# A change to a kernel

A Trainium2 kernel in raw Bass. Each change is traced through the code before it is run; then its result is given, and at the end why.

## The inputs

From the reference program:

~~~python
kernel_name = 'mk_decoder_preln_d1_seqx_r4_39f440'
~~~

The reference program's inputs, by name, type and shape:

~~~text
x: float32 [16, 128, 256]
ctx_1024: float32 [16, 128, 256]
L0_attn_W_qkv: float32 [256, 768]
L0_attn_W_proj: float32 [256, 256]
L0_attn_b_proj: float32 [256]
L0_attn_lambda_q1: float32 [8]
L0_attn_lambda_k1: float32 [8]
L0_attn_lambda_q2: float32 [8]
L0_attn_lambda_k2: float32 [8]
L0_attn_subln_w: float32 [16]
L0_xattn_Wq: float32 [256, 256]
L0_xattn_bq: float32 [256]
L0_xattn_Wk: float32 [256, 256]
L0_xattn_bk: float32 [256]
L0_xattn_Wv: float32 [256, 256]
L0_xattn_bv: float32 [256]
L0_xattn_Wf: float32 [256, 256]
L0_xattn_bf: float32 [256]
L0_ffn_router_w: float32 [256, 16]
L0_ffn_expert_bias: float32 [16]
L0_ffn_shared_w1: float32 [1, 256, 1024]
L0_ffn_shared_w2: float32 [1, 256, 1024]
L0_ffn_shared_w3: float32 [1, 1024, 256]
L0_ffn_routed_w1: float32 [16, 256, 256]
L0_ffn_routed_w2: float32 [16, 256, 256]
L0_ffn_routed_w3: float32 [16, 256, 256]
~~~

## The kernel

This version passes the check below. Parts that the changes do not touch are left out, as marked.

~~~python
from contextlib import ExitStack
import numpy as np
import concourse.bass as bass
from concourse import mybir
ALU = mybir.AluOpType
ACT = mybir.ActivationFunctionType
F32 = mybir.dt.float32
BF16 = mybir.dt.bfloat16
I32 = mybir.dt.int32
U32 = mybir.dt.uint32
AX_X = mybir.AxisListType.X
ds = bass.ds
P = 128
NB, D = 16, 256
T = NB * P
KT = D // P
H, HD = 16, 8
VD = 2 * HD
VP = 32
LAMBDA_INIT = 0.8 - 0.6 * float(np.exp(-0.3 * 12))
EPS = 1e-5
FLT_MAX = float(np.finfo(np.float32).max)
SQ_MAX = (FLT_MAX / VD) ** 0.5 * (1 - 2.0 ** -20)
SUM_MAX = FLT_MAX / VD ** 2
TEMPERATURE = 8.0
NE, RH, SH = 16, 256, 1024
NT = (2 * T + NE * (P - 1)) // P
ZT, EL = 4, 4
CB = 4
NC = NB // CB
CT = CB * P
PAIRS = [(0, 0), (1, 1), (0, 1), (1, 0), (2, 0), (0, 2)]
PARTS_AT = (((0, 1), (2, 0), (2, 2)), ((0, 2), (2, 1)), ((0, 0), (2, 3)))
Q_RUNS = [1, 1, 0]
K_RUNS = [0, 1, 2]
HU = H // 2
MU = 2 * HU
MG = P // 2
PIECES = len(Q_RUNS) + len(K_RUNS)
FETCHES = 2 * PIECES
STORES = 7
UNITS, LEAD = 3, 3
STEPS = 2 * NB
CS = 2 * CB
KQ = len(PAIRS) * HD
KM = KQ + 3
FS = SH // P
WARM = 36
ROUTED_WITH_UP = (0, 0, 2, 2, 2, 3, 3, 2)
W = D + 2
TWO_ONES = float(np.array([0x3F803F80], np.uint32).view(np.float32)[0])
PROJECTED = 3
TURN_AT = (0, 0)
QK_AT = ((1, 0), (2, 0), (3, 0), (4, 0))
VALUES_AT = {2: ((8, 0), (8, 1)), 3: ((16, 0), (16, 1))}
LIFT_AT = (5, 0)
WF_AT, A_AT, B_AT, M_AT = (5, 0), (6, 0), (7, 0), (7, 1)
CTX_AT = {0: (9, 1), 1: (11, 1), 2: (17, 0), 3: (24, 0)}
KEYS_AT = {0: ((10, 0), (10, 1)), 1: ((12, 0), (12, 1)), 2: ((18, 1), (19, 0)), 3: ((24, 1), (25, 0))}
KEYS_IN = {0: (6, 7), 1: (6, 7), 2: (7, 7), 3: (6, 7)}
U_AT = {0: ((14, 1), (15, 0)), 1: ((21, 1), (22, 0))}
OUT_AT = {0: ((13, 0), (13, 1)), 1: ((22, 1), (23, 0)), 2: ((29, 1), (30, 0))}
CLIP_AT = {0: 8, 1: 16, 2: 24}
SQUARE_AT = {0: (9, 1), 1: (17, 1), 2: (25, 0)}
SUM_AT = {0: (10, 0), 1: (18, 0), 2: (25, 1)}
ROOT_AT = {0: ((10, 1), (11, 1)), 1: ((19, 0), (19, 1)), 2: ((26, 0), (26, 1))}
NORM_AT = {0: (12, 0), 1: (20, 0), 2: (27, 1)}
OT_AT = {0: (12, 1), 1: (21, 0), 2: (28, 0)}
ADD_AT = {0: (14, 0), 1: (23, 1), 2: (30, 1)}
STATS_AT = {0: (14, 1), 1: (24, 0), 2: (31, 0)}
SCALE_AT = {0: 15, 1: 24, 2: 31}
NORMAL_AT = {0: (15, 1), 1: (25, 0)}
ROWS_AT = {0: (17, 1), 1: (26, 0)}
SCORES_AT = {0: (18, 0), 1: (26, 1)}
MAX_AT = {0: (18, 1), 1: (27, 0)}
EXP_AT = {0: (19, 0), 1: (27, 1)}
TURN_P_AT = {0: (19, 1), 1: (28, 0)}
WEIGH_AT = {0: (20, 0), 1: (28, 1)}
FO_AT = {0: (20, 1), 1: (29, 0)}
CONTEXT_AT = {0: 17, 1: 27}
CTX_LOAD_AT = {0: 4, 1: 8, 2: 12, 3: 16}
INSIDE = 2
PART_OF = (0, 1, 0, 2)
class Own:
    def __init__(self, eng, sem):
        self.eng, self.sem, self.n = eng, sem, 0
    def mark(self, ins):
        ins.then_inc(self.sem, 1)
        self.n += 1
    def settle(self):
        self.eng.wait_ge(self.sem, self.n)
def decoder_layer(nc, x, ctx_1024, W_qkv, W_proj, b_proj, lq1, lk1, lq2, lk2, subln_w,
# ... lines 93 to 95 left out
    with es:
        def sem(name):
            return es.enter_context(nc.semaphore(name))
        ps = es.enter_context(nc.psum_tensor("ps", [P, 8, 512], F32))
        arena = es.enter_context(nc.sbuf_tensor("arena", [P, 53200], F32))
        BASE = 16512
        def at(offset, name, shape, dt=F32):
            return nc.alloc_sbuf_tensor_at(name, shape, dt, offset=BASE + offset)
        class Shelf:
            def __init__(self, offset, end):
                self.offset, self.end = offset, end
            def put(self, name, shape, dt=F32):
                size = int(np.prod(shape[1:])) * (2 if dt is BF16 else 4)
                tile = at(self.offset, name, shape, dt)
                self.offset += -(-size // 32) * 32
                assert self.offset <= self.end, (name, self.offset, self.end)
                return tile
        X = at(0, "X", [P, NB, D])
# ... lines 114 to 129 left out
            def __init__(self, name):
                self.st = small.put("st" + name, [P, CB, 6])
                self.mv = small.put("mv" + name, [P, CB, 2])
                self.y = small.put("y" + name, [P, CB])
                self.stated = sem("ln_stated" + name)
                self.eps_added = sem("ln_eps_added" + name)
                self.scaled = sem("ln_scaled" + name)
                self.normed = sem("ln_normed" + name)
                self.turned = sem("ln_turned" + name)
                self.put = sem("ln_xT_put" + name)
# ... lines 140 to 151 left out
        OT = steps_.put("OT", [P, 2, 512])
# ... lines 153 to 163 left out
        A_T = at(139264, "A_T", [P, KT, D])
        M_T = at(141312, "M_T", [P, KT, D])
# ... lines 166 to 175 left out
        U = at(160768, "U", [P, NB, D])
# ... lines 177 to 180 left out
        xT3 = [at(o, f"xT3_{c}", [P, KT, CT]) for c, o in enumerate((36864, 40960, 133120, 129024))]
        hTs = at(45056, "hTs", [P, FS, CT])
        sil = at(137216, "sil", [P, 2, CT])
        XN = at(110592, "XN", [P, NB, W])
# ... lines 185 to 197 left out
        before = routing.put("before", [P, NB + 1, NE])
# ... lines 199 to 216 left out
        V = Own(nc.vector, sem("vector_order"))
        G = Own(nc.gpsimd, sem("gpsimd_order"))
# ... lines 219 to 245 left out
        logits_made, logits_put, sigmoided = sem("logits_made"), sem("logits_put"), sem("sigmoided")
        gates_in, ups_made, silued, gated, down_made, shared_added = (
            sem(n) for n in ("gates_in", "ups_made", "silued", "gated", "down_made", "shared_added"))
        router_consts, chosen_both, ranked, slotted, experts_known = (
            sem(n) for n in ("router_consts", "chosen_both", "ranked", "slotted", "experts_known"))
# ... lines 251 to 253 left out
        r_turned, xt_put, r_raised, r_acted, r_gated, r_flipped, ht_put, r_lowered, y_put = (
            sem(n) for n in ("r_turned", "xt_put", "r_raised", "r_acted", "r_gated", "r_flipped", "ht_put", "r_lowered",
                             "y_put"))
        rows_back = [sem(f"rows_back{c}") for c in range(NC)]
        rows_known, spare_made = sem("rows_known"), sem("spare_made")
        routed_added, out_stored = sem("routed_added"), sem("out_stored")
        LATER = 16 * (3 + 2 + 4 + 16 + 4)
        def rows(t, c):
            return t[:, c * CB:(c + 1) * CB]
        def batch(s):
            return s // CS * CB + s % CB
        def parts_of(q, part_):
            return mpart[:, q, 0:6 * HU].rearrange("p (m i a h) -> p i a m h", m=2, i=3, a=2)[:, part_, :, :, :]
        def attn_of(c):
            return Ob[:, c * CB:(c + 1) * CB, :, :, :, :].rearrange("p b a k i d -> p (b a k i) d")
        def wide(v):
            return v[:, :].unsqueeze(1).to_broadcast([P, NB, NE])
        def per_token(v):
            return v.unsqueeze(2).to_broadcast([P, NB, NE])
        def flat(v):
            return v[:, :, :].rearrange("p j e -> p (j e)")
        def qk_bank(c, f):
            return f if c < 2 else 6 + f % 2
        def scores_bank(n):
            return n % 2 * 2 if n < 2 * LEAD else 0
        def xT_of(c):
            return xT_2 if c == 2 else xT
        def tensor_program():
            t = nc.tensor
            def turn(N, n, bank, tile):
                for j in range(CB):
                    t.wait_ge(N.normed, CB * n + j + 1)
                    for k in range(KT):
                        lo = (j % 2 * KT + k) * P
                        r = t.transpose(ps[:, bank + j // 2, lo:lo + P], tile[:, j, k * P:(k + 1) * P], ident[:, :])
                    if j % 2:
                        r.then_inc(N.turned, 1)
            def qk(c, f):
                t.wait_ge(norm.put, 2 * (c + 1))
                if c == 1:
                    t.wait_ge(rests, f + 1)
                if c == 2 and f == 0:
                    t.wait_ge(vt_put, 4)
                if c >= 2 and f >= 2:
                    t.wait_ge(rests, 4 * c + f - 1)
                for k in range(KT):
                    r = t.matmul(ps[:, qk_bank(c, f), :], Wqk[:, k, f, :, :].rearrange("p d m -> p (d m)"), xT_of(c)[:, k, :],
                                 start=(k == 0), stop=(k == KT - 1))
                r.then_inc(qk_made, 1)
            def values(c, i):
                if c == 1:
                    t.wait_ge(vt_put, i + 1)
                if c == 2:
                    t.wait_ge((b_put, m_put_)[i], (2, 1)[i])
                if c == 3:
                    t.wait_ge(u_put, i + 1)
                for j in (2 * i, 2 * i + 1):
                    for k in range(KT):
                        r = t.matmul(ps[:, 6 + i, j % 2 * D:(j % 2 + 1) * D], xT_of(c)[:, k, j * P:(j + 1) * P], Wv_[:, k, :],
                                     start=(k == 0), stop=(k == KT - 1))
                r.then_inc(v_made, 1)
# ... lines 315 to 329 left out
            def turn_max(s):
                t.wait_ge(parted, s + 1)
                if s:
                    t.wait_ge(m_copied, s)
                t.transpose(ps[:, 5, 0:P // 2].bitcast(BF16), mpart[:, s % 4, :], identb[:, :]).then_inc(m_turned, 1)
            def exps(s, a):
# ... lines 336 to 338 left out
                if n:
                    t.wait_ge(exped, n)
                else:
                    t.wait_ge(maxed, 2 * LEAD)
                for h in range(4):
# ... lines 344 to 361 left out
            def turn_wf():
                t.wait_ge(later_in, LATER)
                t.wait_ge(rests, 4 * 3 + 3)
                for e in range(KT):
                    for k in range(KT):
                        r = t.transpose(ps[:, 6, k * D + e * P:k * D + (e + 1) * P],
                                        Wraw[:, 3, e, k * P:(k + 1) * P], ident[:, :])
                r.then_inc(wf_turned, 1)
            def multiply_a():
                t.wait_ge(lifted, 1)
                t.wait_ge(rests, 4 * NC)
                for k in range(KT):
                    for e in range(KT):
                        r = t.matmul(ps[:, 7, k * D:(k + 1) * D], Wraw[:, 1, e, k * P:(k + 1) * P], Wraw[:, 0, e, :],
                                     start=(e == 0), stop=(e == KT - 1))
                r.then_inc(a_made, 1)
            def multiply_biases():
                t.wait_ge(wf_put, 1)
                for e in range(KT):
                    for k in range(KT):
                        r = t.matmul(ps[:, 6, e:e + 1], Wraw[:, 0, k, e * P:(e + 1) * P], bk_c[:, k:k + 1],
                                     start=(k == 0), stop=(k == KT - 1))
                for e in range(KT):
                    r = t.matmul(ps[:, 6, D:2 * D], bv_x[:, e, :], WfT[:, e, :], start=(e == 0), stop=(e == KT - 1))
                r.then_inc(b_made, 1)
            def multiply_m():
                t.wait_ge(a_put, 1)
                for k in range(KT):
                    for e in range(KT):
                        r = t.matmul(ps[:, 7, k * D:(k + 1) * D], Wraw[:, 2, e, k * P:(k + 1) * P], WfT[:, e, :],
                                     start=(e == 0), stop=(e == KT - 1))
                r.then_inc(m_made, 1)
# ... lines 394 to 409 left out
            def project_keys(c, e, bank):
                t.wait_ge(cT_put, 2 * (c + 1))
                if c == 2 and e:
                    t.wait_ge(kT_put, KT * 2 + 1)
                for k in range(KT):
                    r = t.matmul(ps[:, bank, :], A_T[:, k, e * P:(e + 1) * P], cT[c % 2][:, k, :],
                                 start=(k == 0), stop=(k == KT - 1))
                r.then_inc(keys_made, 1)
# ... lines 418 to 496 left out
            def route_logits(c):
                t.wait_ge(norm3.put, 2 * (c + 1))
                if c == 1:
                    t.wait_ge(norm.put, 2 * (NC + c + 3))
                for j in range(CB):
                    for k in range(KT):
                        r = t.matmul(ps[:, 4, j * NE:(j + 1) * NE], xT3[c][:, k, j * P:(j + 1) * P], Wr[:, k, :],
                                     start=(k == 0), stop=(k == KT - 1))
                r.then_inc(logits_made, 1)
            def up(c, f):
                n = FS * c + f
                if f == 0:
                    t.wait_ge(norm3.put, 2 * (c + 1))
                for i, w in enumerate((W1s, W2s)):
                    if n:
                        t.wait_ge((silued, gated)[i], n)
                    for k in range(KT):
                        r = t.matmul(ps[:, i, :], w[:, k, f * P:(f + 1) * P], xT3[c][:, k, :],
                                     start=(k == 0), stop=(k == KT - 1))
                    r.then_inc((gates_in, ups_made)[i], 1)
            def down(c, j):
                n = CB * c + j
                if j == 0:
                    t.wait_ge(gated, FS * (c + 1))
                if n >= 2:
                    t.wait_ge(shared_added, n - 1)
                for f in range(FS):
                    r = t.matmul(ps[:, 2 + j % 2, 0:D], hTs[:, f, j * P:(j + 1) * P], W3s[:, f, :],
                                 start=(f == 0), stop=(f == FS - 1))
                r.then_inc(down_made, 1)
            def cross_scores(c):
                t.wait_ge(norm.put, 2 * (NC + c + 1))
                t.wait_ge(kT_put, 2 * (c + 1))
                for j in range(CB):
                    for k in range(KT):
                        r = t.matmul(ps[:, 6, j * P:(j + 1) * P], xT[:, k, j * P:(j + 1) * P],
                                     kT[:, c, k, j * P:(j + 1) * P], start=(k == 0), stop=(k == KT - 1))
                r.then_inc(s_made, 1)
            def turn_p(c):
                t.wait_ge(p_exped, c + 1)
                for j in range(CB):
                    r = t.transpose(ps[:, 7, j * P:(j + 1) * P], pr_[:, j, :], ident[:, :])
                r.then_inc(p_turned, 1)
            def weigh_values(c):
                t.wait_ge(pT_put, c + 1)
                t.wait_ge(u_put, 2 * (c + 1))
                for j in range(CB):
                    r = t.matmul(ps[:, 6 + j // 2, j % 2 * D:(j % 2 + 1) * D], pT[:, j, :], U[:, c * CB + j, :],
                                 start=True, stop=True)
                    if j % 2:
                        r.then_inc(f_made, 1)
            def turn_x(n):
                p = n % 2
                t.wait_ge(fetched[p], 16 * (n // 2 + 1))
                if n >= 2:
                    t.wait_ge(xt_put, n - 1)
                for k in range(KT):
                    r = t.transpose(ps[:, p, k * P:(k + 1) * P], xg[:, p, k * P:(k + 1) * P], ident[:, :])
                r.then_inc(r_turned, 1)
            def raise_(n):
                p = n % 2
                e = t.value_load(expert_of[0:1, n:n + 1], min_val=0, max_val=NE - 1)
                t.wait_ge(xt_put, n + 1)
                if n >= 2:
                    t.wait_ge(r_gated, n - 1)
                for k in range(KT):
                    r = t.matmul(ps[:, 2 + p, :], xt[:, p, k, :], W12[:, ds(e, 1), k, :].rearrange("p o f -> p (o f)"),
                                 start=(k == 0), stop=(k == KT - 1))
                r.then_inc(r_raised, 1)
            def flip(n):
                p = n % 2
                t.wait_ge(r_gated, n + 1)
                if n >= 2:
                    t.wait_ge(ht_put, n - 1)
                for k in range(KT):
                    r = t.transpose(ps[:, 4 + p, k * P:(k + 1) * P], sa[:, p, k * P:(k + 1) * P], ident[:, :])
                r.then_inc(r_flipped, 1)
            def lower(n):
                p = n % 2
                e = t.value_load(expert_of[0:1, n:n + 1], min_val=0, max_val=NE - 1)
                t.wait_ge(ht_put, n + 1)
                if n >= 2:
                    t.wait_ge(y_put, n - 1)
                for k in range(KT):
                    r = t.matmul(ps[:, 6 + p, 0:D], ht[:, p, k, :], W3[:, ds(e, 1), k, :].rearrange("p o f -> p (o f)"),
                                 start=(k == 0), stop=(k == KT - 1))
                r.then_inc(r_lowered, 1)
# ... lines 584 to 630 left out
            turn(norm3, 0, 4, rows(XN, 0))
            up(0, 0)
            route_logits(0)
            t.wait_ge(u_put, 2 * 3)
            turn_p(2)
            up(0, 1)
            for i in range(2):
                project_values(NC - 1, i, 2 + i)
            weigh_values(2)
            for i in range(2):
                project_o(NC - 1, i, 4 + i)
            up(0, 2)
            t.wait_ge(x_added, 2 * NC)
            turn(norm3, 1, 4, rows(XN, 1))
            up(0, 3)
            t.wait_ge(norm3.put, 4)
            turn(norm, NC + 3, 4, xn)
            t.wait_ge(fo_put, CB * 3)
            up(0, 4)
            cross_scores(3)
            route_logits(1)
            up(0, 5)
            turn_p(3)
            up(0, 6)
            t.wait_ge(logits_put, 2)
            turn(norm3, 2, 4, rows(XN, 2))
            up(0, 7)
            t.wait_ge(u_put, 2 * NC)
            down(0, 0)
            weigh_values(3)
            route_logits(2)
            for j in range(1, CB):
                down(0, j)
            up(1, 0)
            up(1, 1)
            t.wait_ge(logits_put, NC - 1)
            turn(norm3, NC - 1, 4, rows(XN, NC - 1))
            up(1, 2)
            route_logits(NC - 1)
            for f in (3, 4, 5):
                up(1, f)
            t.wait_ge(chosen_both, 1)
            t.wait_ge(router_consts, 1)
            t.matmul(ps[:, 6, 0:NB * NE], earlier[:, :], flat(both), start=True, stop=False)
            t.matmul(ps[:, 6, 0:NB * NE], ones[:, :], before[:, 0:NB, :].rearrange("p b e -> p (b e)"),
                     start=False, stop=True)
            t.matmul(ps[:, 7, 0:NE], ones[:, :], before[:, NB, :], start=True, stop=True).then_inc(ranked, 1)
            for f in (6, 7):
                up(1, f)
            for j in range(CB):
                down(1, j)
            for f in range(FS):
                up(2, f)
            for j in range(CB):
                down(2, j)
            t.wait_ge(experts_known, 1)
            t.wait_ge(slotted, 1)
            t.wait_ge(routed_in, 16 * 3 * (NE // EL))
            t.wait_ge(shared_added, CB * (NC - 1))
            turn_x(0)
            turn_x(1)
            raise_(0)
            turn_x(2)
            raise_(1)
            flip(0)
            for n in range(NT - 1):
                if n + 3 < NT:
                    turn_x(n + 3)
                if n + 2 < NT:
                    raise_(n + 2)
                flip(n + 1)
                lower(n)
            lower(NT - 1)
            t.wait_ge(y_put, NT)
            for f in range(FS):
                up(NC - 1, f)
            for j in range(CB):
                down(NC - 1, j)
        def vector_program():
            v = nc.vector
            def stats(N, n, c):
                for j in range(CB):
                    r = v.bn_stats(N.st[:, j, :], X[:, c * CB + j, :])
                V.mark(r)
                V.settle()
                for j in range(CB):
                    r = v.bn_aggr(N.mv[:, j, :], N.st[:, j, :])
                r.then_inc(N.stated, 1)
            def normalize(N, n, c, tile):
                v.wait_ge(N.scaled, n + 1)
                if n:
                    v.wait_ge(N.turned, 2 * n)
                for j in range(CB):
                    v.tensor_scalar(tile[:, j, 0:D], X[:, c * CB + j, :], N.mv[:, j, 0:1], N.y[:, j:j + 1],
                                    ALU.subtract, ALU.mult).then_inc(N.normed, 1)
            def step(ins):
                V.mark(ins)
                V.settle()
            def subtract_first(c, f):
                n = 4 * c + f
                v.wait_ge(firsts, n + 1)
                if n >= 2:
                    v.wait_ge(thirds, n - 1)
                v.tensor_tensor(rest[:, f % 2, :], ps[:, qk_bank(c, f), :], part[PART_OF[c]][:, 0, f, :], ALU.subtract).then_inc(rests, 1)
            def take_second(c, f):
                v.wait_ge(rests, 4 * c + f + 1)
                if c == 2 and f == 0:
                    v.wait_ge(parts_stored[0], 16 * STORES)
                v.tensor_copy(part[PART_OF[c]][:, 1, f, :], rest[:, f % 2, :]).then_inc(seconds, 1)
            def split(c):
                for f in range(4):
                    subtract_first(c, f)
                    take_second(c, f)
                    if f == 1:
                        normalize(norm, c + 1, c + 1, xn)
            def max_of(s, a):
                if a == 0 and s >= 4:
                    v.wait_ge(parted, s - 3)
                v.wait_ge(scored, 2 * s + a + 1)
                b = scores_bank(2 * s + a)
                v.tensor_reduce(nmax[:, s % 4, a, :, :], ps[:, b:b + 2, :].rearrange("p m (h t) -> p m h t", h=4),
                                AX_X, ALU.max, negate=True).then_inc(maxed, 1)
            def turn_o(s):
                v.wait_ge(pv_done, 2 * s + 2)
                if s >= 2:
                    v.wait_ge(combined, s - 1)
                v.transpose(OT[:, s % 2, :], ps[:, 4, :]).then_inc(o_turned, 1)
            def invert(s):
                v.wait_ge(o_turned, s + 1)
                v.reciprocal(rden[:, s % 2, :, :],
                             OT[:, s % 2, :].rearrange("p (a k d) -> p a k d", a=4, k=4)[:, :, :, VD]).then_inc(inverted, 1)
            def prepare_weights():
                v.wait_ge(later_in, LATER)
                for i in range(2):
                    r = v.tensor_tensor(lam[:, 2 * i, :], lam[:, 2 * i, :], lam[:, 2 * i + 1, :], ALU.mult)
                V.mark(r)
                V.settle()
                for i in range(2):
                    r = v.tensor_reduce(lw[:, i:i + 1], lam[:, 2 * i, :], AX_X, ALU.add)
                r.then_inc(lam_summed, 1)
                v.tensor_scalar(Wp[:, :, :], Wp[:, :, :], sub_c[:, 0:1], 1.0 - LAMBDA_INIT,
                                ALU.mult, ALU.mult).then_inc(wp_made, 1)
            def make_lambda():
                v.wait_ge(lam_exped, 1)
                V.mark(v.tensor_tensor(lw[:, 4:5], lw[:, 3:4], lw[:, 2:3], ALU.subtract))
                V.settle()
                v.tensor_scalar(neg_lam[:, :], lw[:, 4:5], -LAMBDA_INIT, None, ALU.add).then_inc(lam_made, 1)
            def lift_queries():
                V.mark(v.tensor_reduce(lift[:, :], Wraw[:, 0, :, :], AX_X, ALU.add))
                V.settle()
                V.mark(v.tensor_tensor(lift[:, :], bq_c[:, :], lift[:, :], ALU.subtract))
                V.settle()
                V.mark(v.tensor_scalar(lift[:, :], lift[:, :], 1.0 / D, None, ALU.mult))
                V.settle()
                v.tensor_copy(bv_x[:, :, :], bv_c[:, :].unsqueeze(2).to_broadcast([P, KT, P]))
                for e in range(KT):
                    r = v.tensor_scalar(Wraw[:, 0, e, :], Wraw[:, 0, e, :], lift[:, e:e + 1], None, ALU.add)
                r.then_inc(lifted, 1)
            def put_biases():
                v.wait_ge(b_made, 1)
                v.tensor_copy(kb_c[:, :], ps[:, 6, 0:KT]).then_inc(b_put, 1)
                v.tensor_tensor(bf_b[:, :], ps[:, 6, D:2 * D], bf_b[:, :], ALU.add).then_inc(b_put, 1)
            def sum_o(c):
                v.wait_ge(o_squared, c + 1)
                r = v.tensor_reduce(va[:, :], sq[:, :, :], AX_X, ALU.add)
                r.then_inc(o_summed, 1)
                v.wait_ge(o_summed, c + 1)
                v.tensor_scalar(fits[:, :], va[:, :], SUM_MAX, None, ALU.is_le)
                V.mark(v.tensor_scalar(va[:, :], va[:, :], SUM_MAX, float(VD), ALU.min, ALU.mult))
            def start_root(y, w):
                yi = y.bitcast(I32)
                V.settle()
                step(v.tensor_scalar(w, w, EPS, None, ALU.add))
                step(v.tensor_scalar(yi, w.bitcast(I32), 1, None, ALU.logical_shift_right))
                step(v.tensor_scalar(yi, yi, -1.0, float(0x5F3759DF), ALU.mult, ALU.add))
            def improve_root(y, w):
                step(v.tensor_tensor(newton[:, :], y, y, ALU.mult))
                step(v.scalar_tensor_tensor(newton[:, :], newton[:, :], -0.5, w, ALU.mult, ALU.mult))
                step(v.scalar_tensor_tensor(y, newton[:, :], 1.5, y, ALU.add, ALU.mult))
            def root_o(part_):
                if part_ == 0:
                    start_root(yo_[:, :], va[:, :])
                    improve_root(yo_[:, :], va[:, :])
                else:
                    improve_root(yo_[:, :], va[:, :])
                    improve_root(yo_[:, :], va[:, :])
                    step(v.tensor_tensor(yo_[:, :], yo_[:, :], fits[:, :], ALU.mult))
            def norm_o(c):
                step(v.tensor_tensor(attn_of(c), attn_of(c), yo_[:, :].unsqueeze(2).to_broadcast([P, 64, VD]), ALU.mult))
            def turn_attn(c):
                V.settle()
                if c >= 2:
                    v.wait_ge(o_made, 2 * (c - 1))
                v.transpose(oT[:, c % 2, :, :, :].rearrange("p b a t -> p (b a t)"),
                            attn_of(c).rearrange("p b d -> p (b d)")).then_inc(o_normed, 1)
            def add_o(c, bank):
                v.wait_ge(bp_added, CB * (c + 1))
                for i in range(2):
                    v.wait_ge(o_made, 2 * c + i + 1)
                    xi = X[:, c * CB + 2 * i:c * CB + 2 * i + 2, :]
                    v.tensor_tensor(xi, ps[:, bank + i, :].rearrange("p (j d) -> p j d", j=2), xi, ALU.add).then_inc(x_added, 1)
# ... lines 832 to 859 left out
            def max_cross(c):
                v.wait_ge(s_made, c + 1)
                V.mark(v.tensor_reduce(nm[:, :], ps[:, 6, :].rearrange("p (j t) -> p j t", j=CB), AX_X, ALU.max, negate=True))
                V.settle()
                v.tensor_scalar(nm[:, :], nm[:, :], 1.0 / TEMPERATURE, None, ALU.mult).then_inc(nm_made, 1)
            def put_logits(c):
                v.wait_ge(logits_made, c + 1)
                v.tensor_copy(score[:, c * CB:(c + 1) * CB, :].rearrange("p j e -> p (j e)"),
                              ps[:, 4, 0:CB * NE]).then_inc(logits_put, 1)
            def put_fo(c):
                v.wait_ge(p_exped, c + 1)
                if c == 1:
                    v.wait_ge(ctx_added, CB)
                V.mark(v.reciprocal(den[:, :], den[:, :]))
                V.settle()
                for j in range(CB):
                    v.wait_ge(f_made, 2 * c + j // 2 + 1)
                    v.scalar_tensor_tensor(fo[c % 2][:, j, :], ps[:, 6 + j // 2, j % 2 * D:(j % 2 + 1) * D], den[:, j:j + 1],
                                           bf_b[:, :], ALU.mult, ALU.add).then_inc(fo_put, 1)
            def add_cross(c):
                v.wait_ge(ctx_added, CB * (c + 1))
                for i in range(2):
                    v.wait_ge(gelued, 2 * c + i + 1)
                    xi = X[:, c * CB + 2 * i:c * CB + 2 * i + 2, :]
                    v.tensor_tensor(xi, xi, fo[c % 2][:, 2 * i:2 * i + 2, :], ALU.add).then_inc(x_done, 1)
            def gate_up(c, f):
                n = FS * c + f
                v.wait_ge(silued, n + 1)
                v.wait_ge(ups_made, n + 1)
                if c and f == 0:
                    v.wait_ge(down_made, CB * c)
                v.tensor_tensor(hTs[:, f, :], sil[:, f % 2, :], ps[:, 1, :], ALU.mult).then_inc(gated, 1)
            def add_shared(c, j):
                v.wait_ge(down_made, CB * c + j + 1)
                xj = X[:, c * CB + j, :]
                v.tensor_tensor(xj, ps[:, 2 + j % 2, 0:D], xj, ALU.add).then_inc(shared_added, 1)
            def choose(chosen):
                step(v.tensor_reduce(top[:, :], sel[:, :, :], AX_X, ALU.max))
                step(v.tensor_tensor(eq[:, :, :], sel[:, :, :], per_token(top[:, :]), ALU.is_equal))
                step(v.tensor_tensor(eq[:, :, :], eq[:, :, :], wide(back), ALU.mult))
                step(v.tensor_reduce(top[:, :], eq[:, :, :], AX_X, ALU.max))
                step(v.tensor_tensor(chosen[:, :, :], eq[:, :, :], per_token(top[:, :]), ALU.is_equal))
            def route():
                v.wait_ge(router_consts, 1)
                v.wait_ge(sigmoided, 1)
                step(v.tensor_tensor(sel[:, :, :], score[:, :, :], wide(eb), ALU.add))
                choose(first)
                step(v.scalar_tensor_tensor(flat(sel), flat(first), -3.0e38, flat(sel), ALU.mult, ALU.add))
                gate_up(1, 3)
                choose(second)
                step(v.tensor_tensor(both[:, :, :], first[:, :, :], second[:, :, :], ALU.add))
                step(v.memset(before[:, 0, :], 0.0))
                for b in range(NB):
                    if b == 1:
                        gate_up(1, 4)
                    if b == 9:
                        gate_up(1, 5)
                    r = v.tensor_tensor(before[:, b + 1, :], before[:, b, :], both[:, b, :], ALU.add)
                    if b < NB - 1:
# ... lines 919 to 922 left out
                step(v.tensor_scalar(tiles_i[:, :], tiles_i[:, :], 7, None, ALU.logical_shift_right))
                gate_up(1, 6)
                step(v.tensor_copy(tiles[:, :], tiles_i[:, :]))
                step(v.tensor_scalar(e_less[:, :, :], e_less[:, :, :], 0.0, None, ALU.is_gt))
                step(v.tensor_tensor(e_less[:, :, :], e_less[:, :, :], tiles[:, :].unsqueeze(1).to_broadcast([P, NE, NE]),
                                     ALU.mult))
                step(v.tensor_reduce(first_tile[:, :], e_less[:, :, :], AX_X, ALU.add))
                step(v.tensor_tensor(end_tile[:, :], first_tile[:, :], tiles[:, :], ALU.add))
                step(v.tensor_scalar(first_tile[:, :], first_tile[:, :], float(P), None, ALU.mult))
                step(v.tensor_tensor(slot[:, :, :], ps[:, 6, 0:NB * NE].rearrange("p (b e) -> p b e", b=NB),
                                     wide(first_tile), ALU.add))
                gate_up(1, 7)
                for i, chosen in enumerate((first, second)):
                    step(v.tensor_tensor(eq[:, :, :], slot[:, :, :], chosen[:, :, :], ALU.mult))
                    step(v.tensor_reduce(top[:, :], eq[:, :, :], AX_X, ALU.add))
                    r = v.tensor_copy(slot_i[:, i, :], top[:, :])
# ... lines 939 to 941 left out
                for i, chosen in enumerate((first, second)):
                    v.wait_ge(slotted, 1)
                    step(v.tensor_tensor(eq[:, :, :], score[:, :, :], chosen[:, :, :], ALU.mult))
                    step(v.tensor_reduce(gate[:, i, :], eq[:, :, :], AX_X, ALU.add))
                add_shared(1, 0)
# ... lines 947 to 950 left out
            def gate_routed(n):
                p = n % 2
                v.wait_ge(r_acted, n + 1)
                v.tensor_tensor(sa[:, p, :], sa[:, p, :], ps[:, 2 + p, RH:2 * RH], ALU.mult).then_inc(r_gated, 1)
            def put_y(n):
                p = n % 2
                v.wait_ge(r_lowered, n + 1)
                if n >= 2:
                    v.wait_ge(stored[p], 16 * (n // 2))
                v.tensor_copy(yo[:, p, :], ps[:, 6 + p, 0:D]).then_inc(y_put, 1)
            def add_routed(b):
                v.scalar_tensor_tensor(X[:, b, :], yg[:, b, 0, :], gate[:, 0, b:b + 1], X[:, b, :],
                                       ALU.mult, ALU.add).then_inc(routed_added, 1)
                v.wait_ge(routed_added, 2 * b + 1)
                v.scalar_tensor_tensor(X[:, b, :], yg[:, b, 1, :], gate[:, 1, b:b + 1], X[:, b, :],
                                       ALU.mult, ALU.add).then_inc(routed_added, 1)
            v.memset(zero[:, :], 0.0)
            v.memset(minus_half[:, :], -0.5).then_inc(filled, 1)
# ... lines 969 to 1024 left out
            root_o(0)
            gate_up(0, 0)
            root_o(1)
            put_logits(0)
            norm_o(NC - 1)
            turn_attn(NC - 1)
            gate_up(0, 1)
            normalize(norm3, 1, 1, rows(XN, 1))
            put_fo(2)
            add_o(NC - 1, 4)
            v.wait_ge(x_added, 2 * NC)
            stats(norm, NC + 3, 3)
            gate_up(0, 2)
            normalize(norm, NC + 3, 3, xn)
            gate_up(0, 3)
            add_cross(2)
            v.wait_ge(x_done, 6)
            stats(norm3, 2, 2)
            gate_up(0, 4)
            max_cross(3)
            put_logits(1)
            normalize(norm3, 2, 2, rows(XN, 2))
            gate_up(0, 5)
            gate_up(0, 6)
            gate_up(0, 7)
            put_fo(3)
            put_logits(2)
# ... lines 1052 to 1054 left out
            stats(norm3, 3, 3)
            add_shared(0, 1)
            add_shared(0, 2)
            normalize(norm3, 3, 3, rows(XN, 3))
            add_shared(0, 3)
            for f in range(3):
                gate_up(1, f)
            put_logits(NC - 1)
            route()
            for j in range(1, CB):
                add_shared(1, j)
            for f in range(FS):
                gate_up(2, f)
            for j in range(CB):
                add_shared(2, j)
            v.wait_ge(experts_known, 1)
            gate_routed(0)
            gate_routed(1)
            for n in range(NT):
                if n + 2 < NT:
                    gate_routed(n + 2)
                put_y(n)
            b = 0
            for f in range(FS):
                gate_up(NC - 1, f)
                for _ in range(ROUTED_WITH_UP[f]):
                    if b % CB == 0:
                        v.wait_ge(rows_back[b // CB], 16)
                    if b == 0:
                        v.wait_ge(shared_added, CB * (NC - 1))
                    add_routed(b)
                    b += 1
            for j in range(CB):
                if b < NB:
                    add_routed(b)
                    b += 1
                v.wait_ge(routed_added, 2 * ((NC - 1) * CB + j + 1))
                add_shared(NC - 1, j)
        def scalar_program():
            a = nc.scalar
            def fill(tile, value, made):
                nothing = ident[:, 0:1]
                if len(tile.shape) == 3:
                    nothing = nothing.unsqueeze(2)
                a.activation(tile, nothing.to_broadcast(list(tile.shape)), ACT.Copy, scale=0.0,
                             bias=value).then_inc(made, 1)
            def put_turned(N, n, bank, tile, plus=0.0):
                for i in range(2):
                    a.wait_ge(N.turned, 2 * n + i + 1)
                    a.activation(tile[:, :, 2 * i * P:2 * (i + 1) * P].rearrange("p k (j t) -> p k j t", j=2),
                                 ps[:, bank + i, :].rearrange("p (j k t) -> p k j t", j=2, k=KT),
                                 ACT.Copy, bias=plus).then_inc(N.put, 1)
            def put_first(c, f):
                a.wait_ge(qk_made, 4 * c + f + 1)
                if c == 2 and f == 0:
                    a.wait_ge(parts_stored[0], 16 * STORES)
                a.activation(part[PART_OF[c]][:, 0, f, :], ps[:, qk_bank(c, f), :], ACT.Copy).then_inc(firsts, 1)
            def put_second(c, f):
                a.wait_ge(rests, 4 * c + f + 1)
                a.activation(part[PART_OF[c]][:, 1, f, :], rest[:, f % 2, :], ACT.Copy).then_inc(seconds, 1)
            def put_values(c, i):
                if c == 0 and i == 0:
                    a.wait_ge(v_ones, 1)
                if c >= 2:
                    a.wait_ge(pv_done, 2 * CS * (c - 1))
                a.wait_ge(v_made, 2 * c + i + 1)
                a.activation(Vp[:, c % 2, 2 * i:2 * i + 2, :, 0:VD],
                             ps[:, 6 + i, :].rearrange("p (j h d) -> p j h d", j=2, h=H), ACT.Copy).then_inc(vt_put, 1)
            def copy_max(s):
                a.wait_ge(m_turned, s + 1)
                if s >= 4:
                    a.wait_ge(m_put[s % 4], 32 * (s // 4))
                a.activation(mT[:, s % 4, :], ps[:, 5, 0:P // 2].bitcast(BF16), ACT.Copy).then_inc(m_copied, 1)
            def exp(s, a_):
                n = 4 * (s % 2) + 2 * a_
                a.wait_ge(s_done, 2 * s + a_ + 1)
                if s >= 2:
                    a.wait_ge(pv_done, 2 * (s - 2) + a_ + 1)
                a.activation(prob[:, n:n + 2, :], ps[:, 2:4, :], ACT.Exp, scale=HD ** -0.5).then_inc(exped, 1)
            def square_o(c):
                a.wait_ge(o_clipped, c + 1)
                a.activation(sq[:, :, :], sq[:, :, :], ACT.Square, scale=1.0 / VD).then_inc(o_squared, 1)
            def put_weights(tile, bank, made, put):
                a.wait_ge(made, 1)
                a.activation(tile[:, :, :], ps[:, bank, :].rearrange("p (k e) -> p k e", k=KT), ACT.Copy).then_inc(put, 1)
            def put_context(c, bank):
                for i in range(2):
                    a.wait_ge(ctx_turned, 2 * c + i + 1)
                    a.activation(cT[c % 2][:, :, 2 * i * P:2 * (i + 1) * P].rearrange("p k (j t) -> p k j t", j=2),
                                 ps[:, bank + i, :].rearrange("p (j k t) -> p k j t", j=2, k=KT), ACT.Copy).then_inc(cT_put, 1)
            def put_keys(c, e, bank):
                a.wait_ge(keys_made, KT * c + e + 1)
                if c == 0 and e == 0:
                    a.wait_ge(parts_stored[2], 16 * STORES)
                if c == 3 and e == 0:
                    a.wait_ge(thirds, 4 * NC)
                a.activation(kT[:, c, e, :], ps[:, bank, :], ACT.Identity, bias=kb_c[:, e:e + 1]).then_inc(kT_put, 1)
            def put_u(c, i, bank):
                a.wait_ge(vals_made, 2 * c + i + 1)
                a.wait_ge(o_normed, c + 1)
                a.activation(U[:, c * CB + 2 * i:c * CB + 2 * i + 2, :], ps[:, bank, :].rearrange("p (j d) -> p j d", j=2),
                             ACT.Copy).then_inc(u_put, 1)
# ... lines 1157 to 1193 left out
            def exp_cross(c):
                a.wait_ge(nm_made, c + 1)
                for j in range(CB):
                    r = a.activation(pr_[:, j, :], ps[:, 6, j * P:(j + 1) * P], ACT.Exp, scale=1.0 / TEMPERATURE,
                                     bias=nm[:, j:j + 1], accum_out=den[:, j:j + 1])
                r.then_inc(p_exped, 1)
            def put_p(c):
                a.wait_ge(p_turned, c + 1)
                a.activation(pT[:, :, :].rearrange("p b t -> p (b t)"), ps[:, 7, :], ACT.Copy).then_inc(pT_put, 1)
            def gelu(c):
                a.wait_ge(fo_put, CB * (c + 1))
                for i in range(2):
                    a.activation(fo[c % 2][:, 2 * i:2 * i + 2, :], fo[c % 2][:, 2 * i:2 * i + 2, :], ACT.Gelu).then_inc(gelued, 1)
            def silu_up(c, f):
                n = FS * c + f
                a.wait_ge(gates_in, n + 1)
                if n >= 2:
                    a.wait_ge(gated, n - 1)
                a.activation(sil[:, f % 2, :], ps[:, 0, :], ACT.Silu).then_inc(silued, 1)
            def put_x(n):
                p = n % 2
                a.wait_ge(r_turned, n + 1)
                if n >= 2:
                    a.wait_ge(r_raised, n - 1)
                a.activation(xt[:, p, :, :].rearrange("p k t -> p (k t)"), ps[:, p, 0:D], ACT.Copy).then_inc(xt_put, 1)
            def act_routed(n):
                p = n % 2
                a.wait_ge(r_raised, n + 1)
                if n >= 2:
                    a.wait_ge(r_flipped, n - 1)
                a.activation(sa[:, p, :], ps[:, 2 + p, 0:RH], ACT.Silu).then_inc(r_acted, 1)
            def put_h(n):
                p = n % 2
                a.wait_ge(r_flipped, n + 1)
                if n >= 2:
                    a.wait_ge(r_lowered, n - 1)
                a.activation(ht[:, p, :, :].rearrange("p k t -> p (k t)"), ps[:, 4 + p, 0:D], ACT.Copy).then_inc(ht_put, 1)
# ... lines 1231 to 1261 left out
            exp_cross(2)
            put_turned(norm3, 0, 4, xT3[0])
            silu_up(0, 0)
            put_p(2)
            silu_up(0, 1)
            for i in range(2):
                put_u(NC - 1, i, 2 + i)
            silu_up(0, 2)
            put_turned(norm3, 1, 4, xT3[1])
            gelu(2)
            silu_up(0, 3)
            put_turned(norm, NC + 3, 4, xT, 1.0)
            silu_up(0, 4)
            exp_cross(3)
            silu_up(0, 5)
            put_p(3)
            silu_up(0, 6)
            put_turned(norm3, 2, 4, xT3[2])
            silu_up(0, 7)
            gelu(3)
            silu_up(1, 0)
            silu_up(1, 1)
            put_turned(norm3, NC - 1, 4, xT3[NC - 1])
            silu_up(1, 2)
            a.wait_ge(logits_put, NC)
            a.activation(score[:, :, :], score[:, :, :], ACT.Sigmoid).then_inc(sigmoided, 1)
            for f in range(3, FS):
                silu_up(1, f)
            for f in range(FS):
                silu_up(2, f)
            a.wait_ge(experts_known, 1)
            put_x(0)
            put_x(1)
            act_routed(0)
            put_x(2)
            act_routed(1)
            put_h(0)
            for n in range(NT - 1):
                if n + 3 < NT:
                    put_x(n + 3)
                if n + 2 < NT:
                    act_routed(n + 2)
                put_h(n + 1)
            for f in range(FS):
                silu_up(NC - 1, f)
        def gpsimd_program():
            g = nc.gpsimd
            def scale(N, n):
                g.wait_ge(N.stated, n + 1)
                g.tensor_scalar(N.y[:, :], N.mv[:, :, 1], EPS, None, ALU.add).then_inc(N.eps_added, 1)
                g.wait_ge(N.eps_added, n + 1)
                g.tensor_tensor(N.y[:, :], N.y[:, :], minus_half[:, :], ALU.pow).then_inc(N.scaled, 1)
            def add_bias(b):
                g.tensor_tensor(X[:, b, :], X[:, b, :], bp_b[:, :], ALU.add).then_inc(bp_added, 1)
            def put_third(c, f):
                g.wait_ge(seconds, 4 * c + f + 1)
                if c == 2 and f == 0:
                    g.wait_ge(parts_stored[0], 16 * STORES)
                g.tensor_tensor(part[PART_OF[c]][:, 2, f, :], rest[:, f % 2, :], part[PART_OF[c]][:, 1, f, :], ALU.subtract).then_inc(thirds, 1)
            def split_max(s):
                q = s % 4
                g.wait_ge(maxed, 2 * s + 2)
                if s >= 4:
                    g.wait_ge(m_turned, s - 3)
                g.tensor_copy(parts_of(q, 0), nmax[:, q, :, :, :]).then_inc(chained, 1)
                g.wait_ge(chained, 3 * s + 1)
                g.tensor_tensor(mrest[:, q, :, :, :], nmax[:, q, :, :, :], parts_of(q, 0), ALU.subtract).then_inc(chained, 1)
                g.wait_ge(chained, 3 * s + 2)
                g.tensor_copy(parts_of(q, 1), mrest[:, q, :, :, :]).then_inc(chained, 1)
                g.wait_ge(chained, 3 * s + 3)
                g.tensor_tensor(parts_of(q, 2), mrest[:, q, :, :, :], parts_of(q, 1), ALU.subtract).then_inc(parted, 1)
            def combine(s):
# ... lines 1334 to 1337 left out
                if s == 0:
                    g.wait_ge(lam_made, 1)
                g.tensor_scalar(rd[:, :, 1, :], rd[:, :, 1, :], neg_lam[:, 0:1], None, ALU.mult).then_inc(weighed, 1)
                g.wait_ge(weighed, 2 * s + 1)
                for m in range(2):
                    r = g.tensor_tensor(o12[:, m, :, :].rearrange("p a (k d) -> p a k d", k=4), o[:, :, m, :, 0:VD],
                                        rd[:, :, m, :].unsqueeze(3).to_broadcast([P, 2, 4, VD]), ALU.mult)
                r.then_inc(weighed, 1)
                g.wait_ge(weighed, 2 * s + 2)
# ... lines 1347 to 1351 left out
            def clip_o(c):
                g.wait_ge(combined, CS * (c + 1))
                if c:
                    g.wait_ge(o_summed, c)
                g.tensor_scalar(sq[:, :, :], attn_of(c), SQ_MAX * VD, -SQ_MAX * VD, ALU.min, ALU.max).then_inc(o_clipped, 1)
            def know_rows(n):
                p = n % 2
                g.wait_ge(fetched[p], 16 * (n // 2 + 1))
                g.tensor_copy(goes_to[:, n:n + 1], xg[:, p, D:D + 1]).then_inc(rows_known, 1)
            def put_rows(n):
                p = n % 2
                g.wait_ge(y_put, n + 1)
                g.wait_ge(rows_known, n + 1)
                g.indirect_dma_start(
                    out=y_rows, out_offset=bass.IndirectOffsetOnAxis(ap=goes_to[:, n:n + 1].bitcast(U32), axis=0),
                    in_=yo[:, p, :], in_offset=None).then_inc(stored[p], 16)
            def add_context(b):
                if b % CB == 0:
                    g.wait_ge(norm.normed, CB * NC + b + CB)
                g.tensor_tensor(X[:, b, :], X[:, b, :], Cx[:, b, :], ALU.add).then_inc(ctx_added, 1)
# ... lines 1372 to 1457 left out
        def sync_program():
# ... lines 1459 to 1463 left out
            def later(dst, src):
                q.dma_start(dst, src).then_inc(later_in, 16)
            def row(w, n):
                return w.rearrange("(o n) -> o n", o=1).to_broadcast([P, n])
            def store_part(c, i):
                q.wait_ge((firsts, seconds, thirds)[i], 4 * (c + 1))
                for f0, at_ in PARTS_AT[i]:
                    q.dma_start(qk_parts[c, f0:f0 + 2, at_, :, :, :].rearrange("f d m t -> (d m) f t"),
                                part[PART_OF[c]][:, i, f0:f0 + 2, :]).then_inc(parts_stored[c], 16)
# ... lines 1473 to 1486 left out
            def put_max(s):
                u, lo = s // CB % UNITS, s % CB * P
                q.wait_ge(m_copied, s + 1)
                for m in range(2):
                    q.dma_start(Qp[u][MG * m + KQ:MG * m + KM, :, lo:lo + P],
                                mT[3 * HU * m:3 * HU * (m + 1), s % 4, :]).then_inc(m_put[s % 4], 16)
            def fetch_context(c):
                q.dma_start(rows(Cx, c), rows(cv, c)).then_inc(ctx_in[c], 16)
            def zero_slots(n):
                z = min(ZT, NT - n)
                q.dma_start(x_slots[n * P:(n + z) * P, 0:D].rearrange("(n p) d -> p n d", p=P),
                            zero[:, :].unsqueeze(1).to_broadcast([P, z, D])).then_inc(zeroed, 16)
            def fetch_x(n):
                p = n % 2
                if n >= 2:
                    q.wait_ge(r_turned, n - 1)
                    q.wait_ge(rows_known, n - 1)
                q.dma_start(xg[:, p, :], x_slots[n * P:(n + 1) * P, :]).then_inc(fetched[p], 16)
            def put_out(c):
                q.wait_ge(routed_added, 2 * CB * (c + 1))
                q.dma_start(rows(ov, c), rows(X, c)).then_inc(out_stored, 16)
# ... lines 1508 to 1588 left out
            for c in range(NC):
                q.dma_start(rows(yg, c), yv[:, c * CB:(c + 1) * CB, :, :]).then_inc(rows_back[c], 16)
            for c in range(NC - 1):
                put_out(c)
# ... lines 1593 to 1601 left out
_INS = ['x', 'ctx_1024', 'L0_attn_W_qkv', 'L0_attn_W_proj', 'L0_attn_b_proj', 'L0_attn_lambda_q1',
# ... lines 1603 to 1606 left out
def scratch(nc):
    return [nc.dram_tensor("qk_parts", (NC, 4, 4, HD, MU, CT), BF16, kind="Internal").ap(),
            nc.dram_tensor("x_slots", (NT * P, W), F32, kind="Internal").ap(),
            nc.dram_tensor("y_rows", (2 * T + 1 + NT * P, D), F32, kind="Internal").ap()]
def kernel(**inputs):
# ... lines 1612 to 1615 left out
    for name in _INS:
        a = np.ascontiguousarray(inputs[name])
        arrays[f"in_{name}_dram"] = a
        args.append(nc.dram_tensor(f"in_{name}_dram", a.shape, F32, kind="ExternalInput").ap())
    args.append(nc.dram_tensor("out_0_dram", (NB, P, D), F32, kind="ExternalOutput").ap())
# ... lines 1621 to 1625 left out
~~~

## The check

Each version is built for the chip and then run in the instruction-level simulator with its race detector on. The run must end, and the outputs must be finite and agree with the reference within bounds. A version can fail by a data race, a semaphore race, a deadlock, NaN or inf, wrong values, a read of memory that it has not written, or a refusal by the build. The simulator fills memory that was never written with NaN and refuses most reads of bytes that still belong to an earlier tile.

## Change 1, to the kernel above

~~~diff
--- before.py
+++ after.py
@@ -46,7 +46,8 @@
 KM = KQ + 3
 FS = SH // P
 WARM = 36
-ROUTED_WITH_UP = (0, 0, 2, 2, 2, 3, 3, 2)
+AHEAD = 2
+ROUTED_WITH_UP = (0, 0, 0, 0, 2, 3, 4, 3)
 W = D + 2
 TWO_ONES = float(np.array([0x3F803F80], np.uint32).view(np.float32)[0])
 PROJECTED = 3
@@ -276,6 +277,8 @@
             return f if c < 2 else 6 + f % 2
         def scores_bank(n):
             return n % 2 * 2 if n < 2 * LEAD else 0
+        def up_bank(c, f):
+            return 4 if c == NC - 1 and f < AHEAD else 0
         def xT_of(c):
             return xT_2 if c == 2 else xT
         def tensor_program():
@@ -511,7 +514,7 @@
                     if n:
                         t.wait_ge((silued, gated)[i], n)
                     for k in range(KT):
-                        r = t.matmul(ps[:, i, :], w[:, k, f * P:(f + 1) * P], xT3[c][:, k, :],
+                        r = t.matmul(ps[:, up_bank(c, f) + i, :], w[:, k, f * P:(f + 1) * P], xT3[c][:, k, :],
                                      start=(k == 0), stop=(k == KT - 1))
                     r.then_inc((gates_in, ups_made)[i], 1)
             def down(c, j):
@@ -683,6 +686,8 @@
                 up(2, f)
             for j in range(CB):
                 down(2, j)
+            for f in range(AHEAD):
+                up(NC - 1, f)
             t.wait_ge(experts_known, 1)
             t.wait_ge(slotted, 1)
             t.wait_ge(routed_in, 16 * 3 * (NE // EL))
@@ -702,7 +707,7 @@
                 lower(n)
             lower(NT - 1)
             t.wait_ge(y_put, NT)
-            for f in range(FS):
+            for f in range(AHEAD, FS):
                 up(NC - 1, f)
             for j in range(CB):
                 down(NC - 1, j)
@@ -888,7 +893,7 @@
                 v.wait_ge(ups_made, n + 1)
                 if c and f == 0:
                     v.wait_ge(down_made, CB * c)
-                v.tensor_tensor(hTs[:, f, :], sil[:, f % 2, :], ps[:, 1, :], ALU.mult).then_inc(gated, 1)
+                v.tensor_tensor(hTs[:, f, :], sil[:, f % 2, :], ps[:, up_bank(c, f) + 1, :], ALU.mult).then_inc(gated, 1)
             def add_shared(c, j):
                 v.wait_ge(down_made, CB * c + j + 1)
                 xj = X[:, c * CB + j, :]
@@ -1067,6 +1072,8 @@
                 gate_up(2, f)
             for j in range(CB):
                 add_shared(2, j)
+            for f in range(AHEAD):
+                gate_up(NC - 1, f)
             v.wait_ge(experts_known, 1)
             gate_routed(0)
             gate_routed(1)
@@ -1075,7 +1082,7 @@
                     gate_routed(n + 2)
                 put_y(n)
             b = 0
-            for f in range(FS):
+            for f in range(AHEAD, FS):
                 gate_up(NC - 1, f)
                 for _ in range(ROUTED_WITH_UP[f]):
                     if b % CB == 0:
@@ -1086,6 +1093,8 @@
                     b += 1
             for j in range(CB):
                 if b < NB:
+                    if b % CB == 0:
+                        v.wait_ge(rows_back[b // CB], 16)
                     add_routed(b)
                     b += 1
                 v.wait_ge(routed_added, 2 * ((NC - 1) * CB + j + 1))
@@ -1209,7 +1218,7 @@
                 a.wait_ge(gates_in, n + 1)
                 if n >= 2:
                     a.wait_ge(gated, n - 1)
-                a.activation(sil[:, f % 2, :], ps[:, 0, :], ACT.Silu).then_inc(silued, 1)
+                a.activation(sil[:, f % 2, :], ps[:, up_bank(c, f), :], ACT.Silu).then_inc(silued, 1)
             def put_x(n):
                 p = n % 2
                 a.wait_ge(r_turned, n + 1)
@@ -1289,6 +1298,8 @@
                 silu_up(1, f)
             for f in range(FS):
                 silu_up(2, f)
+            for f in range(AHEAD):
+                silu_up(NC - 1, f)
             a.wait_ge(experts_known, 1)
             put_x(0)
             put_x(1)
@@ -1302,7 +1313,7 @@
                 if n + 2 < NT:
                     act_routed(n + 2)
                 put_h(n + 1)
-            for f in range(FS):
+            for f in range(AHEAD, FS):
                 silu_up(NC - 1, f)
         def gpsimd_program():
             g = nc.gpsimd
~~~

### Trace

1. The hunks, in order.
- Constants: `AHEAD = 2`; `ROUTED_WITH_UP` becomes (0,0,0,0,2,3,4,3).
- `up_bank(c, f)`: 4 for chunk 3 with f < 2, otherwise 0.
- `up`: the two matmul outputs move to banks 4 and 5 for (3,0) and (3,1).
- Tensor: `up(3,0)` and `up(3,1)` go ahead of the wait on `experts_known`; the tail loop starts at f = 2.
- `gate_up`: reads `up_bank + 1`.
- Vector: `gate_up(3,0..1)` go before `experts_known`; the tail runs f = 2..7; the last `j` loop gains a wait on `rows_back`.
- `silu_up`: reads `up_bank`.
- Scalar: `silu_up(3,0..1)` go before `experts_known`; the tail starts at 2.

2. Schedule constants. The trips f = 2 and 3 add no routed rows. f = 4 adds b = 0,1; f = 5 adds 2,3,4; f = 6 adds 5..8; f = 7 adds 9,10,11. The total is 12, so four rows remain for the j loop: b = 12..15 at j = 0..3. The old tuple summed to 14 and left two. Is a row added before its data arrive? The test `if b % CB == 0` waits at b = 0, 4 and 8 inside the f loop. At b = 12 the new line `v.wait_ge(rows_back[b // CB], 16)` waits on `rows_back[3]`. All four chunks are covered, each by one DMA of 16. This closes.

3. The j loop's own wait. At j = 0, `add_routed(12)` brings `routed_added` to 26, and the wait is 2*(12+0+1) = 26. At j = 3, b = 15 gives 32, and the wait is 32. Each `add_shared(3, j)` therefore works on X[12+j] after both routed additions to it. `put_out(c)` waits on 8, 16 and 24 for chunks 0..2; X[0..11] receive no later `add_shared`, and the first `add_routed` still waits on `shared_added >= 12`. The vector instructions between have their waits unchanged.

4. Counters for the early pair. `up(3,0)` has n = 24: it waits on `norm3.put >= 8`, then `silued >= 24` and `gated >= 24`. Those are met by `silu_up(2,7)` and `gate_up(2,7)`, which both precede the new calls on their engines. `silu_up(3,0)` waits on `gates_in >= 25` and `gated >= 23`. `gate_up(3,0)` waits on `silued >= 25`, `ups_made >= 25` and `down_made >= 12`. `up(3,1)` has n = 25 and waits on both at 25; `gate_up(3,1)` waits on 26 of each. Every engine still issues n in the order 0..31, so no count changes meaning.

5. Can this wait in a circle? Tensor order is `down(2,3)`, `up(3,0)`, `up(3,1)`, then `experts_known`. `down(2,3)` has n = 11 and needs `shared_added >= 10`, which is X[9]'s addition on Vector, earlier than `gate_up(3,0)`. Vector's `gate_up(3,0)` needs `down_made` 12, which Tensor issues before `up(3,0)`. Scalar has only `silu_up` calls there. None of the three new pairs waits on `experts_known` or on a routed count, so no cycle is formed by them. The body that produces `experts_known` is partly left out (route).

6. Banks 4 and 5 before the early pair. Which readers could still be active? `turn(norm3, 3, 4, ...)` fills both banks, and `put_turned` reads them; `norm3.put >= 8` covers the last read. After that `route_logits(3)` writes bank 4, and `put_logits(3)` reads it on Vector. `up` has no direct wait on `logits_put` 4. But `a.wait_ge(logits_put, NC)` precedes the Sigmoid, `route()` waits on `sigmoided`, and Tensor has already passed `chosen_both` and `gated >= 24`, both later. `put_logits(3)` has completed by a chain of semaphores. Bank 5's older users, `add_o(3, 4)` among them, lie before `turn(norm3, 1, 4, ...)`, which waits on `x_added >= 8`.

7. Between the two early pieces, bank 4 is rewritten by `up(3,1)` after `silued >= 25`, and bank 5 after `gated >= 25`. Each is the reader of (3,0). Every matmul group starts with `start=(k == 0)`, and each has its own 512-column bank, so no open group is cleared by another.

8. Banks 4 and 5 after the early pair. `flip(0)` transposes into bank 4 and `flip(1)` into bank 5. Does `flip(0)` wait for the SiLU read of (3,1) in bank 4? It waits on `r_gated >= 1`, incremented by `gate_routed(0)`, which Vector issues after `gate_up(3,1)`; that one waited on `silued >= 26`. So Scalar's read of bank 4 has finished. For bank 5, `flip(1)` waits on `r_gated >= 2`, which follows `gate_up(3,1)` on the Vector queue. The Trainium skill's PSUM page calls the Vector queue strict FIFO, and its Vector page says that the next operation starts only when the pipe empties. Its same-engine warning concerns a read after a write, which is not this case; Vector's earlier PSUM read is finished when the later `r_gated` fires.

9. Banks 0 and 1. `turn_x(0)` and `turn_x(1)` write them; their last readers are `silu_up(2,7)` and `gate_up(2,7)`, ordered by `gated >= 24`, which `up(3,0)` itself awaited. After the routed loop `up(3,2)` writes banks 0 and 1; its own waits on 26 are met long before. The relevant readers are then `put_x(NT-2)` and `put_x(NT-1)`. `raise_(n)` waits on `xt_put >= n + 1` for every n, so Tensor has seen `xt_put >= NT`. Closed without the removed iterations.

10. Banks 2 and 3 for `down(3, j)`: the last readers are `act_routed` and `gate_routed` for NT-1 (bank 2) and NT-2 (bank 3). `flip(NT-1)` waited on `r_gated >= NT`, and `gate_routed` waits on `r_acted`, so these reads are over.

11. `sil` slots. `silu_up(3,0)` fills slot 0; `gate_up(3,0)` empties it, then `silu_up(3,2)` refills slot 0 after `gated >= 25`. Slot 1 goes the same way at `gated >= 26`. Nothing in `sil` needs to survive the routed loop, since `gate_up(3,1)` precedes it on Vector.

12. `hTs[:, 0]` and `hTs[:, 1]` now have to survive it: written before, read by `down(3, j)` after. The write is ordered after chunk 2's reads by `v.wait_ge(down_made, CB * c)` = 12. `hTs` is P x 8 x 512 F32, 16384 bytes at 45056..61440. Does a routed buffer lie there? `xT3[0..3]` end at 45056 or begin at 129024, `sil` is 137216..141312, `XN` 110592..127104 and `U` 160768..177152: none meets it. The offsets of `xg`, `xt`, `sa`, `ht`, `yo`, the routed weights and `yg` are left out. `yg` was already live beside `hTs` in the tail. No printed line puts a buffer there; this remains the one open point.

13. The inputs held across the loop: `xT3[3]`, `W1s`, `W2s` and `W3s` are needed in the tail both before and after the change. Reading them earlier for f = 0, 1 requires only that they have landed, and `up(2, f)` already uses the same weights; `norm3.put >= 8` covers `xT3[3]`. Operands keep their kinds: F32 PSUM read by Scalar, and one PSUM input plus one SBUF input on Vector, legal by the PSUM page.

14. Weighing. The traced banks, counters, row waits and queue orders all close. The riskiest new access is `up(3,1)` in banks 4 and 5 against the first flips, closed by `t.wait_ge(r_gated, n + 1)` behind `gate_up(3,1)`. The longer life of `hTs` rests on placements not printed. The forecast is that the version passes.

Verdict before the run: it passes the check (chance of passing: 83 in 100).

### Result

The version passed the check. It also gave the right result on a Trainium2 chip.

## Why change 1 passed

A near version failed with a data race:

~~~text
RaceCondition: Single-core race (core 0)
READ(yg_163) without proper synchronization with prior op WRITE(yg_163) that updates rows_back3 to 16, but this READ only waited on rows_back3 >= 0. The prior op is SDMA packets on HWDGE queue of SP (qSPDynamicHW) engines 0,1,2,3,4,5,6,7,8,9,10,11,12,13,14,15 (#307 on engine 0).
Prior Instruction I-9562 :  SP DMACopy out=[dt.float32@yg_163_set+6144:[[8192, 128], [512, 4], [1, 512]]] in=[dt.float32@y_rows_set+786688:[[512, 128], [65536, 4], [1, 512]]] queue=qSPDynamicHW mode=Copy oob_is_err=True cce_op=AluOpType.bypass single_packet=False ant_dge_precooked=True  update:S[rows_back3]+=16
[cut]
~~~

From that version to this one:

~~~diff
--- before.py
+++ after.py
@@ -1094,4 +1094,6 @@
             for j in range(CB):
                 if b < NB:
+                    if b % CB == 0:
+                        v.wait_ge(rows_back[b // CB], 16)
                     add_routed(b)
                     b += 1
~~~

The place that breaks most easily is the wait on `rows_back`, which stands inside the loops that consume `yg`. With `ROUTED_WITH_UP = (0, 0, 0, 0, 2, 3, 4, 3)` and the tail starting at f = 2, the f loop adds 2 + 3 + 4 + 3 = 12 rows, b = 0 to 11. Its own test `if b % CB == 0` therefore waits at b = 0, 4 and 8 only. Row 12, the first of chunk 3, falls into the `for j in range(CB)` loop. The two added lines, `if b % CB == 0:` and `v.wait_ge(rows_back[b // CB], 16)`, wait there on `rows_back[3]`.

The near version lacks exactly these lines. Its message says that the read of `yg_163` "only waited on rows_back3 >= 0" against the DMA that "updates rows_back3 to 16". That DMA writes rows 12 to 15 of `yg`, so the reader is likely `add_routed(12)`.

In the kernel before the change the old tuple placed 14 rows in the f loop, so b = 12 was met there and waited; only rows 14 and 15 came later. The deciding rule, from the message and the Trainium skill's DMA page, is that data have landed only at the full 16. The early banks 4 and 5 are kept safe from the flips by `t.wait_ge(r_gated, n + 1)` in `flip`.

The trace in hindsight. The forecast was right. Step 2 decided it: 12 rows in the f loop, the wait at b = 12 on `rows_back[3]`. No conclusion of the trace proved false, but step 8 overstates the Vector page, which adds that a next operation that is not held starts earlier; the order on bank 5 rests on the strict FIFO of the Vector queue, and the passing run bears it out. Step 12 left the placement of the routed buffers beside `hTs` open, since their offsets are not printed; the passing run found no overlap that spoils `hTs` there. Step 5 likewise rested on the part of `route` left out; the run ended, so no circle exists. Neither was a fault, and the check found none in this version.

To carry over. When a count table shifts work from one loop to a later one, find which loop now meets the first item of each DMA chunk, and check that this loop carries that chunk's wait.
